# A change to a kernel

A Trainium2 kernel in raw Bass for eight cores. Each change is traced through the code before it is run; then its result is given, and at the end why.

## The inputs

From the reference program:

~~~python
kernel_name = 'mk_seq_preln_d1_jaxref_1024_d74f6b'
def setup_inputs(seed: int = 0):
    np.random.seed(seed)
    _w = jnp.asarray
    def _L0_attn_setup():
        import math
        import jax, jax.numpy as jnp
        import numpy as np
        HEADS = 16
        REL_WINDOW = 128
        key = jax.random.key(seed)
        k1, k2, k3, k4, k5 = jax.random.split(key, 5)
        b, s, d = (2, 2048, 1024)
        hd = d // HEADS
        R = 2 * REL_WINDOW + 1
        return {'x': jax.random.normal(k1, (b, s, d), dtype=jnp.float32), 'Wqkv': jax.random.normal(k2, (3 * d, d), dtype=jnp.float32) * (1.0 / math.sqrt(d)), 'bqkv': jax.random.normal(k3, (3 * d,), dtype=jnp.float32) * 0.02, 'Wr': jax.random.normal(k4, (R, hd), dtype=jnp.float32) * (1.0 / math.sqrt(hd)), 'br': jax.random.normal(k5, (R,), dtype=jnp.float32) * 0.02}
    _L0_attn_in = _L0_attn_setup()
    def _L0_ffn_setup():
        import jax, jax.numpy as jnp
        import numpy as np
        H_DIM, E_DIM = (1024, 512)
        N_SHARED, N_ROUTED, TOP_K = (2, 16, 4)
        B, S = (4, 2048)
        key = jax.random.key(seed)
        ks = jax.random.split(key, 6)
        sc = 1.0 / np.sqrt(H_DIM)
        ec = 1.0 / np.sqrt(E_DIM)
        return {'x': jax.random.normal(ks[0], (B, S, H_DIM), dtype=jnp.float32), 'shared_up': jax.random.uniform(ks[1], (N_SHARED, E_DIM, H_DIM), jnp.float32, -sc, sc), 'shared_down': jax.random.uniform(ks[2], (N_SHARED, H_DIM, E_DIM), jnp.float32, -ec, ec), 'routed_up': jax.random.uniform(ks[3], (N_ROUTED, E_DIM, H_DIM), jnp.float32, -sc, sc), 'routed_down': jax.random.uniform(ks[4], (N_ROUTED, H_DIM, E_DIM), jnp.float32, -ec, ec), 'router_w': jax.random.uniform(ks[5], (N_ROUTED, H_DIM), jnp.float32, -sc, sc)}
    _L0_ffn_in = _L0_ffn_setup()
    _d = {
        "L0_attn_x": _L0_attn_in["x"],
        "L0_attn_Wqkv": _L0_attn_in["Wqkv"],
        "L0_attn_bqkv": _L0_attn_in["bqkv"],
        "L0_attn_Wr": _L0_attn_in["Wr"],
        "L0_attn_br": _L0_attn_in["br"],
        "L0_ffn_shared_up": _L0_ffn_in["shared_up"],
        "L0_ffn_shared_down": _L0_ffn_in["shared_down"],
        "L0_ffn_routed_up": _L0_ffn_in["routed_up"],
        "L0_ffn_routed_down": _L0_ffn_in["routed_down"],
        "L0_ffn_router_w": _L0_ffn_in["router_w"],
    }
    _x0 = _d["L0_attn_x"]
    _d["L0_attn_x"] = jax.random.normal(jax.random.fold_in(jax.random.key(seed), 1), (4, 4096, 1024), dtype=_x0.dtype)
    del _x0
    return _d
~~~

## The kernel

This version passes the check below. Parts that the changes do not touch are left out, as marked.

~~~python
import contextlib
import numpy as np
import ml_dtypes
import concourse.bass as bass
import concourse.mybir as mybir
from concourse.bass_utils import run_bass_kernel_spmd
F32 = mybir.dt.float32
BF16 = mybir.dt.bfloat16
AF = mybir.ActivationFunctionType
ALU = mybir.AluOpType
AX = mybir.AxisListType
BF = ml_dtypes.bfloat16
H, HD, D, S, NQ = 16, 64, 1024, 4096, 2048
NKC, NQT, NE, ED = 32, 16, 18, 512
NG = 32
EPS = 1e-5
MSLACK = 24.0
VR, VL, VO, VB = 0, 1, 2, 3
def band_piece(kc, qt):
    p = (kc if kc != 31 else -1) - qt + 1
    return p if 0 <= p < 3 else None
BAND = (20, 22, 24, 26, 28, 30)
def kc_at(c):
    q4, i = 4 * (c // NKC % 4), c % NKC
    if i in BAND:
        return (q4 - 1 + BAND.index(i)) % NKC
    return (q4 + 5 + i - sum(b < i for b in BAND)) % NKC
def rp_step(g, j):
    return (2 if g == 0 else 22 if g == 1 else (g - 1) * NKC + 13) + 2 * j
def score_banks():
    qk, rp, had, k = {}, {}, [None] * 3, 0
    for c in range(NG * NKC):
        n = 3 if c < (NG - 1) * NKC else 2
        k = k % n
        qk[c] = (k, had[k])
        had[k] = ("exp", c)
        k += 1
        for g in (0, c // NKC + 1):
            for j in range(4):
                if g < NG and rp_step(g, j) == c:
# ... lines 41 to 45 left out
def up_at(th, e, i):
    if e < 2:
        return th * 144 + i // 4 * 8 + e * 4 + i % 4
    return th * 144 + e * 8 + i
def down_at(th, e, i):
    if e < 2:
        return th * 288 + i // 8 * 16 + e * 8 + i % 8
    return th * 288 + e * 16 + i
def q_spans(qblk, kc):
    out = []
    for j in range(4):
        qt = qblk * 4 + j
        if band_piece(kc, qt) is not None:
            v = VB
        elif kc >= 16:
            v = VO
        else:
            v = VR if kc > qt else VL
        if out and out[-1][2] == v:
            out[-1][1] = j + 1
# ... lines 66 to 68 left out
def build_program():
    nc = bass.Bass("TRN2", target_bir_lowering=False)
    es = contextlib.ExitStack()
    din = lambda n, s, dt=F32: nc.dram_tensor(n, s, dt, kind="ExternalInput")
    xT = din("xT", [D, S])
    wqT = din("wqT", [D, D]); wkT = din("wkT", [D, D]); wvT = din("wvT", [D, D])
    bq_i = din("bq", [128, 8]); bk_i = din("bk", [128, 8])
# ... lines 76 to 84 left out
    out_d = nc.dram_tensor("out", [D, NQ], F32, kind="ExternalOutput")
    k_hbm = nc.dram_tensor("k_hbm", [8, 128, S], BF16)
    q_hbm = nc.dram_tensor("q_hbm", [8, 128, NQ], BF16)
    v_hbm = nc.dram_tensor("v_hbm", [NKC, 128, D], BF16)
    e_hbm = nc.dram_tensor("e_hbm", [2, 64, NQ], BF16)
    gate_hbm = nc.dram_tensor("gate_hbm", [2, 16, 1024], BF16)
    rp_hbm = nc.dram_tensor("rp_hbm", [2, 8, 128, 512], BF16)
    sbt = lambda n, s, dt: es.enter_context(nc.sbuf_tensor(n, s, dt))
    x_own = sbt("x_own", [128, 16384], F32)
    big1 = sbt("big1", [128, 24576], BF16)
    f32s = sbt("f32s", [128, 8192], F32)
# ... lines 96 to 98 left out
    edgt = sbt("edgt", [128, 2048], F32)
    ones_bf = sbt("ones_bf", [128, 128], BF16)
    mean_bf = sbt("mean_bf", [128, 128], BF16)
    iden_bf = sbt("iden_bf", [128, 128], BF16)
# ... lines 103 to 110 left out
    wraug = sbt("wraug", [128, 512], BF16)
    scal = sbt("scal", [128, 32], F32)
    scb = sbt("scb", [128, 128], BF16)
    wrt_sb = sbt("wrt_sb", [128, 128], BF16)
    rowbf = sbt("rowbf", [128, 2048], BF16)
    X_B = bass.AP(x_own, 0, [[16384, 128], [1, 16384]]).bitcast(BF16)
    B1_F = bass.AP(big1, 0, [[24576, 128], [1, 24576]]).bitcast(F32)
    F32S_B = bass.AP(f32s, 0, [[8192, 128], [1, 8192]]).bitcast(BF16)
    wq, wk, wv = [X_B[:, i * 8192:(i + 1) * 8192] for i in range(3)]
    xslab = [x_own[:, 12288:16384], B1_F[:, 4096:8192]]
    xlnsl = [big3[:, 0:4096], big3[:, 4096:8192], big1[:, 0:4096]]
    T1 = f32c[:, 0:1024]
    BC1 = f32c[:, 1024:1536]
    BC2 = f32c[:, 1536:2048]
    sqn = f32c[0:64, 2048:4096]
    edg = edgt[0:64, :]
    kst = [bfc[:, i * 512:(i + 1) * 512] for i in range(4)]
    sqr = [bfc[:, 2048 + i * 512:2560 + i * 512] for i in range(4)]
    vstage = [F32S_B[:, 6144 + i * 1024:7168 + i * 1024] for i in range(2)]
    xsq = [F32S_B[:, 8192 + i * 512:8704 + i * 512] for i in range(2)]
    ebf = F32S_B[0:64, 8192:12288]
    kaug = [[big1[:, (b * 2 + hh) * 4096:(b * 2 + hh + 1) * 4096] for hh in range(2)]
            for b in range(2)]
    qaug = [[big1[:, 16384 + (b * 2 + hh) * 2048:16384 + (b * 2 + hh + 1) * 2048]
             for hh in range(2)] for b in range(2)]
    vaug = [F32S_B[:, b * 6144:(b + 1) * 6144] for b in range(2)]
    rpsb = F32S_B[:, 12288:16384]
    pos = [big3[:, b * 3072:(b + 1) * 3072] for b in range(2)]
# ... lines 139 to 152 left out
    MX, SM = route[:, 512:520], route[:, 520:528]
# ... lines 154 to 158 left out
    SP = [es.enter_context(nc.psum_tensor("SP0", [128, 1024], F32)),
          es.enter_context(nc.psum_tensor("SP1", [128, 1024], F32))]
    OA = es.enter_context(nc.psum_tensor("OA", [128, 512], F32))
    OB = es.enter_context(nc.psum_tensor("OB", [128, 512], F32))
    SP.append(es.enter_context(nc.psum_tensor("SP2", [128, 1024], F32)))
    PP = [SP[2][:, 0:512], SP[2][:, 512:1024]]
    qk_bank, rp_bank, st_had = score_banks()
    OO = [OA, OB]
    VP = SP[0]
    UP = [SP[0][:, 0:512], SP[0][:, 512:1024]]
    DN = [SP[1][:, 0:512], SP[1][:, 512:1024], OA[:, :], OB[:, :]]
    NRM = SP[1][0:64, 0:512]
    EDP = SP[1][0:64, 512:1024]
    def sems(names):
        return [es.enter_context(nc.semaphore(n)) for n in names.split()]
    d_const, d_w, d_wk, d_wq, d_wv, d_br, d_xo, d_e = sems(
        "d_const d_w d_wk d_wq d_wv d_br d_xo d_e")
    d_x = sems("d_x0 d_x1")
    d_vst = sems("d_vst0 d_vst1")
    d_kst = sems("d_kst0 d_kst1 d_kst2 d_kst3")
    v_rows0, t_bc0, v_bc0, v_wr2, v_mx, s_sq0, p_ones = sems(
        "v_rows0 t_bc0 v_bc0 v_wr2 v_mx s_sq0 p_ones")
    s_cast, s_sq, t_sq, v_st, v_var, s_rs, v_xln = sems(
        "s_cast s_sq t_sq v_st v_var s_rs v_xln")
    t_pr, s_pr, t_v, v_v, v_sqp, t_nrm, v_nk, s_nq, v_ed, v_km, s_km, v_e = sems(
        "t_pr s_pr t_v v_v v_sqp t_nrm v_nk s_nq v_ed v_km s_km v_e")
    d_k = sems("d_k0 d_k1")
    d_v = sems("d_v0 d_v1")
    d_q = sems("d_q0 d_q1")
    d_er = sems("d_er0 d_er1")
    d_pos = sems("d_pos0 d_pos1")
    d_rpw, t_rp, v_rp, v_patch = sems("d_rpw t_rp v_rp v_patch")
    t_qk, s_exp, t_pv, t_oa, v_oa, v_ob, v_epf = sems("t_qk s_exp t_pv t_oa v_oa v_ob v_epf")
    d_wrt, d_gst, d_out = sems("d_wrt d_gst d_out")
    d_gb = sems("d_gb0 d_gb1")
    d_wu = sems("d_wu0 d_wu1")
    d_wd = sems("d_wd0 d_wd1")
    v_c2, v_q2, s_c2, s_q2, t_s2, v_st2, v_var2, s_rs2, v_x2 = sems(
        "v_c2 v_q2 s_c2 s_q2 t_s2 v_st2 v_var2 s_rs2 v_x2")
    t_lg, v_lg, s_ex, v_g, t_gt, v_gt = sems("t_lg v_lg s_ex v_g t_gt v_gt")
    t_u, s_u, v_ac, t_d, v_d = sems("t_u s_u v_ac t_d v_d")
    pr_base = [16 * s if s < 4 else 64 + 8 * (s - 4) for s in range(9)]
    def sync_x(E, s_i):
        E.dma_start(out=xslab[s_i % 2].rearrange("p (c q) -> p c q", c=8),
                    in_=bass.AP(xT, s_i * 512, [[S, 128], [128 * S, 8], [1, 512]])
                    ).then_inc(d_x[s_i % 2], 16)
    def sync_q_rows(E, g):
        b, ch, q0 = g % 2, g // 4, (g % 4) * 512
        for hh in range(2):
            E.dma_start(out=qaug[b][hh][0:64, :].rearrange("p (v q) -> p v q", v=4),
                        in_=bass.AP(q_hbm, (ch * 128 + hh * 64) * NQ + q0,
                                    [[NQ, 64], [0, 4], [1, 512]])).then_inc(d_q[b], 16)
    def sync_e_store(E, blk):
        E.wait_ge(v_e, blk + 1)
        E.dma_start(out=bass.AP(e_hbm, blk * 512, [[NQ, 64], [64 * NQ, 2], [1, 512]]),
                    in_=ebf.rearrange("p (n q) -> p n q", n=2)[:, :, blk * 512:(blk + 1) * 512]
                    ).then_inc(d_e, 16)
    def sync_e_rows(E, g):
        b, ch, q0 = g % 2, g // 4, (g % 4) * 512
        E.wait_ge(d_e, 16 * min(g + 1, 4))
        for hh in range(2):
            E.dma_start(out=qaug[b][hh][64:66, :].rearrange("p (v q) -> p v q", v=4),
                        in_=bass.AP(e_hbm, (ch * 2 + hh) * NQ + q0,
                                    [[64 * NQ, 2], [16 * NQ, 4], [1, 512]])
                        ).then_inc(d_er[b], 16)
    def sync_pos(E, g):
        b = g % 2
        E.wait_ge(v_rp, 8 * (g + 1))
        E.dma_start(out=bass.AP(rp_hbm, b * 8 * 128 * 512,
                                [[512, 128], [128 * 512, 8], [1, 512]]),
                    in_=rpsb.rearrange("p (n r) -> p n r", n=8)).then_inc(d_rpw, 16)
        E.wait_ge(d_rpw, 16 * (g + 1))
        E.dma_start(out=pos[b].rearrange("p (n k) -> p n k", n=8),
                    in_=bass.AP(rp_hbm, b * 8 * 128 * 512 + 128,
                                [[511, 128], [128 * 512, 8], [1, 384]])
                    ).then_inc(d_pos[b], 16)
    def sync_gates(E, th):
        E.wait_ge(v_gt, 2 * (th + 1))
        E.dma_start(out=gate_hbm.ap()[th], in_=gateT[th]).then_inc(d_gst, 16)
        E.wait_ge(d_gst, 16 * (th + 1))
        for r_i in range(th * 16, th * 16 + 16):
            if r_i >= 2:
                E.wait_ge(v_ac, 8 * (r_i - 1))
            E.dma_start(out=gbc[r_i % 2], in_=bass.AP(gate_hbm, r_i * 1024, [[0, 128], [1, 1024]])
                        ).then_inc(d_gb[r_i % 2], 16)
    def sync_program(E):
        sync_x(E, 0)
        for dst, s in ((iden_bf[:, :], iden_i.ap()), (iota_sb[:, :], iota_i.ap()),
                       (nbr[:, :], nbr_i.ap()),
                       (hsel[:, :].rearrange("p (f c) -> p f c", f=8), hsel_i.ap()),
                       (bq_sb[:, :], bq_i.ap()), (bk8_sb[:, :], bk_i.ap()),
                       (f32c[0:1, 2048:3072], bv_row.ap()),
                       (bedge[0:64, :], bedge_i.ap()),
                       (f32c[0:1, 3072:3584], brpad_i.ap())):
            E.dma_start(out=dst, in_=s).then_inc(d_const, 16)
        sync_x(E, 1)
        E.wait_ge(v_rows0, 1)
        E.dma_start(out=wraug[66:67, :], in_=rowbf[0:1, 1024:1536]).then_inc(d_br, 16)
        E.dma_start(out=wraug[67:68, :], in_=rowbf[0:1, 1536:2048]).then_inc(d_br, 16)
        E.wait_ge(v_xln, 1)
        sync_x(E, 2)
        for s_i in range(8):
            for j in range(pr_base[s_i + 1] - pr_base[s_i]):
                g = pr_base[s_i] + j
                hbm = k_hbm if j < 8 else q_hbm
                E.wait_ge(s_pr, g + 1)
                E.dma_start(out=hbm.ap()[j % 8, :, s_i * 512:(s_i + 1) * 512],
                            in_=kst[g % 4]).then_inc(d_kst[g % 4], 16)
            if s_i == 1:
                E.wait_ge(d_kst[0], 16 * 3)
                E.wait_ge(p_ones, 1)
                sync_q_rows(E, 0)
            for tc in range(4):
                kc = s_i * 4 + tc
                if s_i == 7 and tc == 2:
                    sync_e_store(E, 0)
                E.wait_ge(v_v, 2 * kc + 2)
                E.dma_start(out=v_hbm.ap()[kc], in_=vstage[kc % 2]).then_inc(d_vst[kc % 2], 16)
                if tc == 2 and s_i + 3 < 8:
                    E.wait_ge(v_xln, s_i + 2)
                    sync_x(E, s_i + 3)
                if s_i == 7 and tc == 2:
                    sync_e_rows(E, 0)
        E.wait_ge(d_kst[0], 16 * 7)
        sync_q_rows(E, 1)
        sync_e_store(E, 1)
        E.wait_ge(t_v, 64)
        for c in range(8):
            E.dma_start(out=x_own[:, c * 2048:(c + 1) * 2048],
                        in_=xT.ap()[c * 128:(c + 1) * 128, 0:2048]).then_inc(d_xo, 16)
        sync_e_rows(E, 1)
        sync_pos(E, 0)
        sync_e_store(E, 2)
        sync_e_store(E, 3)
        sync_pos(E, 1)
        for i in range(4):
            E.wait_ge(d_kst[i], 16 * 24)
        for g in range(1, NG - 1):
            E.wait_ge(t_qk, NKC * g)
            sync_q_rows(E, g + 1)
            sync_e_rows(E, g + 1)
            sync_pos(E, g + 1)
        for th in range(2):
            if th == 0:
                sync_gates(E, 0)
            for i in range(16):
                c, jp = i // 2, i % 2
                q0 = th * 1024 + jp * 512
                E.wait_ge(v_d, down_at(th, NE - 1, i) + 1)
                E.dma_start(out=out_d.ap()[c * 128:(c + 1) * 128, q0:q0 + 512],
                            in_=x_own[:, c * 2048 + q0:c * 2048 + q0 + 512]).then_inc(d_out, 16)
            if th == 0:
                sync_gates(E, 1)
        E.wait_ge(d_out, 16 * 32)
    def gpsimd_k_load(E, ch):
        for hh in range(2):
            E.dma_start(out=kaug[ch % 2][hh][0:64, :],
                        in_=k_hbm.ap()[ch, hh * 64:(hh + 1) * 64, :]).then_inc(d_k[ch % 2], 16)
    def gpsimd_v_load(E, ch, lo, hi):
        va = vaug[ch % 2].rearrange("p (k c) -> p k c", c=192)
        for hh in range(2):
            E.dma_start(out=va[:, lo:hi, hh * 128:hh * 128 + 64],
                        in_=bass.AP(v_hbm, lo * 128 * D + ch * 128 + hh * 64,
                                    [[D, 128], [128 * D, hi - lo], [1, 64]])
                        ).then_inc(d_v[ch % 2], 16)
    def gpsimd_program(E):
        E.dma_start(out=wraug[0:64, :], in_=wrpadT.ap()).then_inc(d_w, 16)
        E.dma_start(out=wedge[:, :].rearrange("p (f c) -> p f c", f=8),
                    in_=wedge_i.ap()).then_inc(d_w, 16)
        E.dma_start(out=wrt_sb[:, :].rearrange("p (c r) -> p c r", c=8),
                    in_=bass.AP(wrtT, 0, [[16, 128], [128 * 16, 8], [1, 16]])).then_inc(d_wrt, 16)
        for dst, src, sem in ((wk, wkT, d_wk), (wq, wqT, d_wq), (wv, wvT, d_wv)):
            for c in range(8):
                E.dma_start(out=dst[:, c * 1024:(c + 1) * 1024],
                            in_=src.ap()[c * 128:(c + 1) * 128, :]).then_inc(sem, 16)
        E.memset(big1[64:68, 16384:24576], 1.0)
        E.drain()
        E.memset(vaug[0].rearrange("p (k c) -> p k c", c=192)[:, :, 64:128], 1.0)
        E.drain().then_inc(p_ones, 1)
        E.wait_ge(t_v, 48)
        E.memset(big1[64:66, 0:8192], 1.0)
        E.drain().then_inc(p_ones, 1)
        E.wait_ge(v_xln, 8)
        E.memset(big1[64:66, 8192:16384], 1.0)
        E.drain().then_inc(p_ones, 1)
        E.wait_ge(d_vst[0], 16 * 14)
        E.wait_ge(d_vst[1], 16 * 14)
        gpsimd_v_load(E, 0, 0, 28)
        E.wait_ge(d_kst[0], 16 * 23)
        gpsimd_k_load(E, 0)
        E.wait_ge(d_vst[0], 16 * 16)
        E.wait_ge(d_vst[1], 16 * 16)
        gpsimd_v_load(E, 0, 28, 32)
        for i in range(4):
            E.wait_ge(d_kst[i], 16 * 24)
        E.wait_ge(d_e, 64)
        E.memset(vaug[1].rearrange("p (k c) -> p k c", c=192)[:, :, 64:128], 1.0)
        E.drain().then_inc(p_ones, 1)
        for ch in range(1, 8):
            if ch >= 2:
                E.wait_ge(t_pv, 4 * NKC * (ch - 1))
            gpsimd_k_load(E, ch)
            gpsimd_v_load(E, ch, 0, 32)
        for th in range(2):
            for e in range(NE):
                n = th * NE + e
                if n == 0:
                    E.wait_ge(t_pv, 28 * NKC)
                elif n == 1:
                    E.wait_ge(d_rpw, 16 * NG)
                    E.wait_ge(v_patch, 16)
                else:
                    E.wait_ge(t_u, up_at((n - 2) // NE, (n - 2) % NE, 7) + 1)
                E.dma_start(out=wup[e % 2].rearrange("p (c q) -> p c q", c=8),
                            in_=bass.AP(wupT, e * D * ED, [[ED, 128], [128 * ED, 8], [1, ED]])
                            ).then_inc(d_wu[e % 2], 16)
                if n == 0:
                    E.wait_ge(t_qk, 31 * NKC)
                elif n == 1:
                    E.wait_ge(t_pv, NG * NKC)
                else:
                    E.wait_ge(t_d, down_at((n - 2) // NE, (n - 2) % NE, 15) + 1)
                E.dma_start(out=wdn[e % 2].rearrange("p (c q) -> p c q", c=4),
                            in_=bass.AP(wdnT, e * D * ED, [[D, 128], [128 * D, 4], [1, D]])
                            ).then_inc(d_wd[e % 2], 16)
    def mm(E, dst, lhsT, rhs, start, stop):
        return E.matmul(dst, lhsT, rhs, start=start, stop=stop, skip_group_check=True)
# ... lines 386 to 402 left out
    def tensor_stats(E, s_i, c):
        n = s_i * 8 + c
        if c == 0 and s_i:
            E.wait_ge(v_st, s_i)
        E.wait_ge(s_cast, n + 1)
        mm(E, OA[:, :], mean_bf[:, :], xlnsl[s_i % 3][:, c * 512:(c + 1) * 512], c == 0, c == 7)
        E.wait_ge(s_sq, n + 1)
        mm(E, OB[:, :], mean_bf[:, :], xsq[c % 2], c == 0, c == 7).then_inc(t_sq, 1)
    def tensor_bank(E, had):
        if had is not None and had[0] == "exp":
            E.wait_ge(s_exp, had[1] + 1)
        elif had is not None:
            E.wait_ge(v_rp, had[1] * 8 + had[2] * 2 + 2)
    def tensor_rp(E, g, jr):
        k, had = rp_bank[g, jr]
        tensor_bank(E, had)
        for r in (2 * jr, 2 * jr + 1):
            j = r % 4
            mm(E, SP[k][:, r % 2 * 512:r % 2 * 512 + 257],
               qaug[g % 2][r // 4][0:68, VB * 512 + j * 128:VB * 512 + (j + 1) * 128],
               wraug[0:68, 128:385], True, True).then_inc(t_rp, 1)
    def tensor_qk(E, c):
        g, kc = c // NKC, kc_at(c)
        b, qblk = g % 2, g % 4
        spans = q_spans(qblk, kc)
        k, had = qk_bank[c]
        tensor_bank(E, had)
        for hh in range(2):
            k_t = kaug[(g // 4) % 2][hh][0:66, kc * 128:(kc + 1) * 128]
            bank = SP[k][:, hh * 512:(hh + 1) * 512]
            for lo, hi, v in spans:
                r = mm(E, bank[:, lo * 128:hi * 128], k_t,
                       qaug[b][hh][0:66, v * 512 + lo * 128:v * 512 + hi * 128],
                       True, v != VB)
                if v == VB:
                    for j in range(lo, hi):
                        col = (hh * 4 + j) * 384 + band_piece(kc, qblk * 4 + j) * 128
                        r = mm(E, bank[:, j * 128:(j + 1) * 128], pos[b][:, col:col + 128],
                               iden_bf[:, :], False, j == hi - 1)
        r.then_inc(t_qk, 1)
    def tensor_pv(E, c):
        g, i, kc = c // NKC, c % NKC, kc_at(c)
        E.wait_ge(s_exp, c + 1)
        va = vaug[(g // 4) % 2]
        if c % (4 * NKC) == 0:
            p = c // (4 * NKC)
            E.wait_ge(d_v[p % 2], 32 * (p // 2 + 1) + (32 if p % 2 == 0 else 0))
        for hh in range(2):
            if i == 0 and g:
                E.wait_ge(v_oa if hh == 0 else v_ob, g)
            r = mm(E, OO[hh][:, :], va[:, kc * 192 + hh * 64:kc * 192 + hh * 64 + 128],
                   pch[c % 4][:, hh * 512:(hh + 1) * 512], i == 0, i == NKC - 1)
            if hh == 0 and i == NKC - 1:
                r.then_inc(t_oa, 1)
        r.then_inc(t_pv, 1)
    def tensor_stats2(E, blk, c):
        n = blk * 8 + c
        E.wait_ge(v_c2 if blk < 2 else s_c2, n % 16 + 1)
        mm(E, PP[0], mean_bf[:, :],
           xln2[blk // 2][:, c * 1024 + blk % 2 * 512:c * 1024 + blk % 2 * 512 + 512],
           c == 0, c == 7)
        E.wait_ge(v_q2 if blk < 2 else s_q2, n % 16 + 1)
        mm(E, PP[1], mean_bf[:, :], xsqe[c % 4], c == 0, c == 7).then_inc(t_s2, 1)
    def tensor_logits(E, th):
        for tc in range(8):
            for dc in range(8):
                r = mm(E, PP[0][:, tc * 16:(tc + 1) * 16],
                       xln2[th][:, dc * 1024 + tc * 128:dc * 1024 + (tc + 1) * 128],
                       wrt_sb[:, dc * 16:(dc + 1) * 16], dc == 0, dc == 7)
        r.then_inc(t_lg, 1)
    def tensor_gates(E, th):
        E.wait_ge(v_g, th + 1)
        for tc in range(8):
            r = mm(E, PP[tc // 4][0:16, tc % 4 * 128:(tc % 4 + 1) * 128],
                   scb[:, tc * 16:(tc + 1) * 16], iden_bf[:, :], True, True)
        r.then_inc(t_gt, 1)
    def tensor_up(E, th, e, i):
        ec, jp = (i % 4, i // 4) if e < 2 else (i // 2, i % 2)
        n, u = th * NE + e, up_at(th, e, i)
        if i == 0:
            E.wait_ge(d_wu[e % 2], 16 * (n // 2 + 1))
        if u >= 2:
            E.wait_ge(s_u, u - 1)
        for dc in range(8):
            r = mm(E, UP[u % 2], wup[e % 2][:, dc * 512 + ec * 128:dc * 512 + (ec + 1) * 128],
                   xln2[th][:, dc * 1024 + jp * 512:dc * 1024 + (jp + 1) * 512],
                   dc == 0, dc == 7)
        r.then_inc(t_u, 1)
# ... lines 491 to 509 left out
    def tensor_program(E):
        E.wait_ge(v_rows0, 1)
        for jp in range(2):
            mm(E, VP[:, jp * 512:(jp + 1) * 512], ones_bf[0:1, :],
               rowbf[0:1, jp * 512:(jp + 1) * 512], True, True)
        mm(E, PP[0][0:64, :], ones_bf[0:1, 0:64], rowbf[0:1, 1024:1536], True, True)
        E.wait_ge(v_wr2, 1)
        mm(E, PP[1][0:64, :], ones_bf[0:64, 0:64], sqr[0][0:64, :],
           True, True).then_inc(t_bc0, 1)
        E.wait_ge(v_bc0, 1)
        for c in range(8):
            tensor_stats(E, 0, c)
        for s_i in range(8):
# ... lines 523 to 527 left out
            for u in range(n_g + 8):
# ... lines 529 to 541 left out
                else:
# ... lines 543 to 549 left out
                    for dc in range(8):
                        r = mm(E, VP[:, jp * 512:(jp + 1) * 512],
                               x_s[:, dc * 512 + tc * 128:dc * 512 + (tc + 1) * 128],
                               wv[:, dc * 1024 + jp * 512:dc * 1024 + (jp + 1) * 512],
                               dc == 0, dc == 7)
                    r.then_inc(t_v, 1)
                    if h and s_i + 2 < 8:
                        tensor_stats(E, s_i + 2, h - 1)
# ... lines 558 to 566 left out
        E.wait_ge(d_br, 32)
        for c in range(NG * NKC):
            g, i, kc = c // NKC, c % NKC, kc_at(c)
            qblk, ch = g % 4, g // 4
            if i == 0:
                E.wait_ge(d_q[g % 2], 32 * (g // 2 + 1))
                E.wait_ge(d_er[g % 2], 32 * (g // 2 + 1))
                if qblk == 0:
                    E.wait_ge(p_ones, 2 if ch == 0 else 4)
                    E.wait_ge(d_k[ch % 2], 32 * (ch // 2 + 1))
            if i == BAND[0]:
                E.wait_ge(d_pos[g % 2], 16 * (g // 2 + 1))
            if qblk == 0 and kc == 31:
                E.wait_ge(v_patch, 2 * ch + 1)
            if qblk == 3 and kc == 16:
                E.wait_ge(v_patch, 2 * ch + 2)
            tensor_qk(E, c)
            for gr in (0, g + 1):
# ... lines 585 to 598 left out
            if c >= 3 and not (g and i == 3):
                if g and i == 4:
                    tensor_pv(E, c - 4)
                tensor_pv(E, c - 3)
        for c in range(NG * NKC - 3, NG * NKC):
            tensor_pv(E, c)
        for th in range(2):
# ... lines 606 to 651 left out
    def vector_rp(E, g):
        for r in range(8):
            n = g * 8 + r
            E.wait_ge(t_rp, n + 1)
            if r == 0 and g:
                E.wait_ge(d_rpw, 16 * g)
            lg = SP[rp_bank[g, r // 2][0]][:, r % 2 * 512:r % 2 * 512 + 257]
            E.tensor_copy(rpsb[:, r * 512 + 128:r * 512 + 385], lg)
            E.tensor_copy(rpsb[:, r * 512:r * 512 + 128], lg[:, 0:1].to_broadcast([128, 128]))
            E.tensor_copy(rpsb[:, r * 512 + 385:(r + 1) * 512],
                          lg[:, 256:257].to_broadcast([128, 127]))
            E.drain().then_inc(v_rp, 1)
    def vector_patch(E, g):
        if g % 4 in (0, 3):
            j, p, ecol, col = (0, 0, 384, 0) if g % 4 == 0 else (3, 2, 128, 1)
            E.drain()
            for hh in range(2):
                E.tensor_copy(scal[:, 24 + hh:25 + hh],
                              rpsb[:, (hh * 4 + j) * 512 + ecol:(hh * 4 + j) * 512 + ecol + 1])
            E.drain()
            E.wait_ge(d_pos[g % 2], 16 * (g // 2 + 1))
            for hh in range(2):
                at = (hh * 4 + j) * 384 + p * 128
                E.tensor_scalar(ptmp, pos[g % 2][:, at:at + 128], scal[:, 24 + hh:25 + hh],
                                nbr[:, col:col + 1], ALU.subtract, ALU.mult)
                E.drain()
                E.tensor_scalar(pos[g % 2][:, at:at + 128], ptmp, scal[:, 24 + hh:25 + hh],
                                None, ALU.add)
                E.drain()
            E.drain().then_inc(v_patch, 1)
    def vector_ln(E, s_i, k):
        b = s_i % 2
        if k == 0:
            E.wait_ge(t_sq, (s_i + 1) * 8)
            E.tensor_copy(BC1, OA[:, :])
            E.drain()
            E.tensor_mul(BC2, BC1, BC1)
            E.drain()
        elif k == 1:
            E.tensor_sub(BC2, OB[:, :], BC2)
            E.drain().then_inc(v_st, 1)
            E.tensor_scalar(BC2, BC2, 1.0, EPS, ALU.mult, ALU.add)
            E.drain()
        elif k == 2:
            E.reciprocal(BC2[:, 0:256], BC2[:, 0:256])
        elif k == 3:
            E.reciprocal(BC2[:, 256:512], BC2[:, 256:512])
            E.drain().then_inc(v_var, 1)
        else:
            c = (k - 4) // 2 * 2
            t3 = T1.rearrange("p (c q) -> p c q", c=2)
            if k % 2 == 0:
                E.tensor_sub(t3, xslab[b][:, c * 512:(c + 2) * 512].rearrange(
                    "p (c q) -> p c q", c=2), BC1.unsqueeze(1).to_broadcast([128, 2, 512]))
                E.drain()
            else:
                if k == 5:
                    E.wait_ge(s_rs, s_i + 1)
                E.tensor_mul(xlnsl[s_i % 3][:, c * 512:(c + 2) * 512].rearrange(
                    "p (c q) -> p c q", c=2), t3, BC2.unsqueeze(1).to_broadcast([128, 2, 512]))
                E.drain()
                if k == 11:
                    E.drain().then_inc(v_xln, 1)
    def vector_bias_rows(E, blk):
        lo, hi = blk * 512, (blk + 1) * 512
        ET = f32c[0:64, lo:hi]
        E.tensor_scalar(ET, sqn[:, lo:hi], scal[0:64, 18:19], scal[0:64, 5:6], ALU.mult, ALU.add)
        E.drain()
        E.tensor_sub(ET, edg[:, lo:hi], ET)
        E.drain()
        E.tensor_copy(ebf[:, lo:hi], ET)
        E.drain()
        E.tensor_sub(ebf[:, 2048 + lo:2048 + hi], ET, ebf[:, lo:hi])
        E.drain().then_inc(v_e, 1)
    def vector_finish(E, g):
        E.reciprocal(rec[0:64, :], osb[0][64:128, :])
        E.reciprocal(rec[64:128, :], osb[1][0:64, :])
        E.drain()
        E.tensor_mul(onm[0:64, :], osb[0][0:64, :], rec[0:64, :])
        E.tensor_mul(onm[64:128, :], osb[1][64:128, :], rec[64:128, :])
        E.drain()
        if g == 0:
            E.wait_ge(d_xo, 8 * 16)
        dst = x_own[:, (g // 4) * 2048 + (g % 4) * 512:(g // 4) * 2048 + (g % 4) * 512 + 512]
        E.tensor_add(dst, dst, onm)
        E.drain().then_inc(v_epf, 1)
    def vector_out(E, g):
        E.wait_ge(t_oa, g + 1)
        E.tensor_copy(osb[0], OA[:, :]).then_inc(v_oa, 1)
        E.wait_ge(t_pv, NKC * (g + 1))
        E.tensor_copy(osb[1], OB[:, :]).then_inc(v_ob, 1)
        E.drain()
    def vector_cast2(E, blk, lo, hi):
        for c in range(lo, hi):
            n = blk * 8 + c
            x_c = x_own[:, c * 2048 + blk * 512:c * 2048 + (blk + 1) * 512]
            E.tensor_copy(xln2[0][:, c * 1024 + blk * 512:c * 1024 + (blk + 1) * 512],
                          x_c).then_inc(v_c2, 1)
            if n >= 4:
                E.wait_ge(t_s2, n - 3)
            E.tensor_mul(xsqe[c % 4], x_c, x_c).then_inc(v_q2, 1)
    def vector_ln2(E, blk, k):
        if k == 0:
# ... lines 755 to 758 left out
            E.drain()
        elif k == 1:
            E.tensor_sub(BC2e[blk], PP[1], BC2e[blk])
            E.drain().then_inc(v_st2, 1)
            E.tensor_scalar(BC2e[blk], BC2e[blk], 1.0, EPS, ALU.mult, ALU.add)
            E.drain()
        elif k == 2:
            E.reciprocal(BC2e[blk][:, 0:256], BC2e[blk][:, 0:256])
        elif k == 3:
            E.reciprocal(BC2e[blk][:, 256:512], BC2e[blk][:, 256:512])
            E.drain().then_inc(v_var2, 1)
        else:
            c = (k - 4) // 2 * 2
            t3 = T1e.rearrange("p (c q) -> p c q", c=2)
            x3 = x_own[:, :].rearrange("p (c q) -> p c q", c=8)
            o3 = xln2[blk // 2].rearrange("p (c q) -> p c q", c=8)
            if k % 2 == 0:
# ... lines 776 to 786 left out
    def vector_route(E, th, k):
        wide = lambda a: a.unsqueeze(2).to_broadcast([128, 8, 16])
        if k == 0:
# ... lines 790 to 794 left out
            E.drain().then_inc(v_lg, 1)
        elif k == 1:
            E.wait_ge(s_ex, th + 1)
            E.reduce_sum(SM, W1, axis=AX.X)
# ... lines 799 to 805 left out
            E.drain()
        elif k < 6:
            E.reduce_max(MX, W0, axis=AX.X)
            E.drain()
            E.tensor_tensor(W2, W0, wide(MX), ALU.is_ge)
            E.drain()
            E.tensor_scalar(W2, W2, 1e30, -1e30, ALU.mult, ALU.add)
            E.drain()
            E.tensor_sub(W2, W2, iota_sb[:, :].unsqueeze(1).to_broadcast([128, 8, 16]))
# ... lines 815 to 819 left out
            E.tensor_add(KEEP, KEEP, W2)
            E.scalar_tensor_tensor(W0, W2, -1e30, W0, ALU.mult, ALU.add)
            E.drain()
        else:
# ... lines 824 to 827 left out
    def vector_gateT(E, th):
        E.wait_ge(t_gt, th + 1)
        for jp in range(2):
            E.tensor_copy(gateT[th][:, jp * 512:(jp + 1) * 512],
                          PP[jp][0:16, :]).then_inc(v_gt, 1)
    def vector_act(E, th, e, i):
        ec, jp = i // 2, i % 2
        n, r_i = th * NE + e, th * 16 + e - 2
        if i == 0:
            E.wait_ge(d_gb[r_i % 2], 16 * (r_i // 2 + 1))
            if n >= 2:
                E.wait_ge(t_d, down_at((n - 2) // NE, (n - 2) % NE, 15) + 1)
        E.wait_ge(s_u, up_at(th, e, i) + 1)
        E.tensor_mul(act[e % 2][:, ec * 1024 + jp * 512:ec * 1024 + (jp + 1) * 512],
                     gel[(r_i * 8 + i) % 4], gbc[r_i % 2][:, jp * 512:(jp + 1) * 512]
                     ).then_inc(v_ac, 1)
    def vector_down(E, th, e, i):
        hc, jp = (i % 8, i // 8) if e < 2 else (i // 2, i % 2)
        d = down_at(th, e, i)
        at = hc * 2048 + th * 1024 + jp * 512
        E.wait_ge(t_d, d + 1)
        E.tensor_add(x_own[:, at:at + 512], x_own[:, at:at + 512], DN[d % 4]).then_inc(v_d, 1)
    def vector_program(E):
        E.wait_ge(d_const, 9 * 16)
        E.memset(ones_bf[:, :], 1.0)
        E.memset(mean_bf[:, :], 1.0 / 1024)
        E.memset(wraug[64:68, :], 0.0)
        E.tensor_scalar(bk8_sb[:, :], bk8_sb[:, :], 0.125, None, ALU.mult)
        E.tensor_copy(rowbf[0:1, 0:1024], f32c[0:1, 2048:3072])
        E.tensor_copy(rowbf[0:1, 1024:1536], f32c[0:1, 3072:3584])
# ... lines 858 to 865 left out
        E.tensor_copy(f32c[0:64, 0:512], PP[0][0:64, :])
        E.reduce_max(scal[0:64, 0:1], PP[1][0:64, 128:385], axis=AX.X)
        E.drain().then_inc(v_mx, 1)
        E.tensor_scalar(f32c[0:64, 512:1024], f32c[0:64, 0:512], -1.0, None, ALU.mult)
        E.drain()
        E.tensor_max(f32c[0:64, 512:1024], f32c[0:64, 512:1024], f32c[0:64, 0:512])
        E.drain()
        E.reduce_max(scal[0:64, 3:4], f32c[0:64, 640:897], axis=AX.X)
        E.drain()
        E.tensor_scalar(scal[0:64, 5:6], scal[0:64, 3:4], -MSLACK, None, ALU.add)
        E.drain().then_inc(v_bc0, 1)
        for k in range(12):
            vector_ln(E, 0, k)
        for s_i in range(8):
            n_g = pr_base[s_i + 1] - pr_base[s_i]
            for u in range(n_g + 8):
                if u == 11:
                    E.wait_ge(t_nrm, pr_base[s_i] + 8)
                    E.reduce_max(scal[0:64, 8 + s_i:9 + s_i], NRM, axis=AX.X
                                 ).then_inc(v_nk, 1)
                    if s_i == 7:
                        E.drain()
                        E.reduce_max(scal[0:64, 16:17], scal[0:64, 8:16], axis=AX.X)
                        E.drain().then_inc(v_km, 1)
                        E.wait_ge(s_km, 1)
                        E.tensor_add(scal[0:64, 18:19], scal[0:64, 17:18], scal[0:64, 2:3])
                        E.drain()
                        E.wait_ge(s_nq, 4)
                        vector_bias_rows(E, 0)
                if u == 19 and n_g == 16:
                    E.wait_ge(t_nrm, pr_base[s_i] + 16)
                    E.tensor_scalar(edg[:, s_i * 512:(s_i + 1) * 512], EDP, bedge[0:64, 0:1],
                                    None, ALU.add).then_inc(v_ed, 1)
                if u < n_g:
                    g = pr_base[s_i] + u
                    E.wait_ge(s_pr, g + 1)
                    if g >= 4:
                        E.wait_ge(t_nrm, g - 3)
                    E.tensor_mul(sqr[g % 4], kst[g % 4], kst[g % 4]).then_inc(v_sqp, 1)
                else:
                    h = u - n_g
                    kc, jp = s_i * 4 + h // 2, h % 2
                    E.wait_ge(t_v, s_i * 8 + h + 1)
                    if kc >= 2:
                        E.wait_ge(d_vst[kc % 2], 16 * (kc // 2))
                    E.tensor_add(vstage[kc % 2][:, jp * 512:(jp + 1) * 512],
                                 VP[:, jp * 512:(jp + 1) * 512],
                                 bVbc[:, jp * 512:(jp + 1) * 512]).then_inc(v_v, 1)
                k = u - 9 if s_i == 0 else u
                if s_i + 1 < 8 and 0 <= k < 12:
                    vector_ln(E, s_i + 1, k)
        vector_bias_rows(E, 1)
        vector_rp(E, 0)
        vector_bias_rows(E, 2)
        vector_bias_rows(E, 3)
        for g in range(NG - 2):
            if g == 0:
                vector_patch(E, 0)
            vector_rp(E, g + 1)
            vector_patch(E, g + 1)
            vector_out(E, g)
            vector_finish(E, g)
        vector_rp(E, NG - 1)
        E.wait_ge(t_qk, 28 * NKC)
        vector_cast2(E, 0, 0, 4)
        vector_out(E, NG - 2)
        vector_cast2(E, 0, 4, 8)
        for k in range(4):
            vector_ln2(E, 0, k)
# ... lines 935 to 979 left out
    def scalar_stats(E, s_i, c):
        n = s_i * 8 + c
        if c == 0:
            E.wait_ge(d_x[s_i % 2], 16 * (s_i // 2 + 1))
            if s_i >= 3:
                E.wait_ge(t_v, 8 * (s_i - 2))
        x_c = xslab[s_i % 2][:, c * 512:(c + 1) * 512]
        E.copy(xlnsl[s_i % 3][:, c * 512:(c + 1) * 512], x_c).then_inc(s_cast, 1)
        if n >= 2:
            E.wait_ge(t_sq, n - 1)
        E.square(xsq[c % 2], x_c).then_inc(s_sq, 1)
    def scalar_rstd(E, s_i):
        E.wait_ge(v_var, s_i + 1)
        E.sqrt(BC2, BC2).then_inc(s_rs, 1)
    def scalar_cast2(E, blk):
        for c in range(8):
            n = blk * 8 + c
            x_c = x_own[:, c * 2048 + blk * 512:c * 2048 + (blk + 1) * 512]
            E.copy(xln2[1][:, c * 1024 + blk % 2 * 512:c * 1024 + blk % 2 * 512 + 512],
                   x_c).then_inc(s_c2, 1)
            E.wait_ge(t_s2, n - 3)
            E.square(xsqe[c % 4], x_c).then_inc(s_q2, 1)
    def scalar_rstd2(E, blk):
        E.wait_ge(v_var2, blk + 1)
        E.sqrt(BC2e[blk], BC2e[blk]).then_inc(s_rs2, 1)
    def scalar_route(E, th):
        E.wait_ge(v_lg, th + 1)
        E.activation(W1, W0, AF.Exp).then_inc(s_ex, 1)
    def scalar_gelu(E, th, e, i):
        ec, jp = (i % 4, i // 4) if e < 2 else (i // 2, i % 2)
# ... lines 1010 to 1021 left out
    def scalar_program(E):
        E.wait_ge(v_mx, 1)
        E.sqrt(scal[0:64, 2:3], scal[0:64, 0:1]).then_inc(s_sq0, 1)
        E.wait_ge(d_const, 9 * 16)
        for c in range(8):
            scalar_stats(E, 0, c)
        scalar_rstd(E, 0)
        for s_i in range(8):
# ... lines 1030 to 1036 left out
                if s_i == 0 and j == 14:
                    scalar_rstd(E, 1)
                if 0 < s_i < 7 and j == 5:
                    scalar_rstd(E, s_i + 1)
                E.wait_ge(t_pr, g + 1)
                if g >= 4:
                    E.wait_ge(d_kst[g % 4], 16 * (g // 4))
                    E.wait_ge(t_nrm, g - 3)
                if g == 0:
                    E.wait_ge(v_rows0, 1)
                E.activation(kst[g % 4], PP[g % 2][:, :], AF.Identity, bias=bias[:, fc:fc + 1],
                             scale=0.125 if j < 8 else 1.0).then_inc(s_pr, 1)
            for c in range(8):
                if s_i + 2 < 8:
                    scalar_stats(E, s_i + 2, c)
                if n_g == 16 and c == 4:
                    E.wait_ge(t_nrm, pr_base[s_i] + 16)
                    E.sqrt(sqn[:, s_i * 512:(s_i + 1) * 512], NRM).then_inc(s_nq, 1)
        E.wait_ge(v_km, 1)
        E.sqrt(scal[0:64, 17:18], scal[0:64, 16:17]).then_inc(s_km, 1)
        for c in range(NG * NKC):
            E.wait_ge(t_qk, c + 1)
            if c >= 4:
                E.wait_ge(t_pv, c - 3)
            E.activation(pch[c % 4], SP[qk_bank[c][0]][:, :], AF.Exp).then_inc(s_exp, 1)
            if c == (NG - 1) * NKC + 17:
                scalar_rstd2(E, 0)
        scalar_rstd2(E, 1)
        for th in range(2):
            for i in range(4):
                scalar_gelu(E, th, 0, i)
            for i in range(4):
                scalar_gelu(E, th, 1, i)
            if th == 0:
                scalar_route(E, 0)
            for e in range(2):
                for i in range(4, 8):
                    scalar_gelu(E, th, e, i)
            for e in range(2, NE):
                if th == 0 and e in (7, 11):
                    scalar_rstd2(E, 2 if e == 7 else 3)
# ... lines 1078 to 1091 left out
_CACHE = {}
def _prep_core_inputs(inputs, c):
# ... lines 1094 to 1096 left out
    if key not in _CACHE:
        Wqkv = np.asarray(inputs["L0_attn_Wqkv"]).reshape(16, 3, 64, 1024)
        WQ = Wqkv[:, 0].reshape(1024, 1024)
        WK = Wqkv[:, 1].reshape(1024, 1024)
        WV = Wqkv[:, 2].reshape(1024, 1024)
# ... lines 1102 to 1148 left out
    d = {k: v for k, v in shared.items() if k not in ("WrT", "br")}
    d.update(xT=xTc, wedge=wedge, bedge=bedge, nbr=nbr)
    return d
_NC = None
def kernel(**inputs):
    global _NC
    in_maps = [_prep_core_inputs(inputs, c) for c in range(8)]
    if _NC is None:
        _NC = build_program()
# ... lines 1158 to 1166 left out
~~~

## The check

Each version is built for the chip and then run in the instruction-level simulator with its race detector on. The run must end, and the outputs must be finite and agree with the reference within bounds. A version can fail by a data race, a semaphore race, a deadlock, NaN or inf, wrong values, a read of memory that it has not written, or a refusal by the build. The simulator fills memory that was never written with NaN and refuses most reads of bytes that still belong to an earlier tile.

## Change 1, to the kernel above

~~~diff
--- before.py
+++ after.py
@@ -184,6 +184,7 @@
         "t_pr s_pr t_v v_v v_sqp t_nrm v_nk s_nq v_ed v_km s_km v_e")
     d_k = sems("d_k0 d_k1")
     d_v = sems("d_v0 d_v1")
+    d_va = sems("d_va0 d_va1 d_va2")
     d_q = sems("d_q0 d_q1")
     d_er = sems("d_er0 d_er1")
     d_pos = sems("d_pos0 d_pos1")
@@ -232,6 +233,11 @@
                     in_=bass.AP(rp_hbm, b * 8 * 128 * 512 + 128,
                                 [[511, 128], [128 * 512, 8], [1, 384]])
                     ).then_inc(d_pos[b], 16)
+    def sync_x_own(E, c):
+        if c:
+            E.wait_ge(d_xo, 16 * c)
+        E.dma_start(out=x_own[:, c * 2048:(c + 1) * 2048],
+                    in_=xT.ap()[c * 128:(c + 1) * 128, 0:2048]).then_inc(d_xo, 16)
     def sync_gates(E, th):
         E.wait_ge(v_gt, 2 * (th + 1))
         E.dma_start(out=gate_hbm.ap()[th], in_=gateT[th]).then_inc(d_gst, 16)
@@ -282,12 +288,10 @@
         E.wait_ge(d_kst[0], 16 * 7)
         sync_q_rows(E, 1)
         sync_e_store(E, 1)
-        E.wait_ge(t_v, 64)
-        for c in range(8):
-            E.dma_start(out=x_own[:, c * 2048:(c + 1) * 2048],
-                        in_=xT.ap()[c * 128:(c + 1) * 128, 0:2048]).then_inc(d_xo, 16)
         sync_e_rows(E, 1)
         sync_pos(E, 0)
+        E.wait_ge(t_v, 64)
+        sync_x_own(E, 0)
         sync_e_store(E, 2)
         sync_e_store(E, 3)
         sync_pos(E, 1)
@@ -297,6 +301,8 @@
             E.wait_ge(t_qk, NKC * g)
             sync_q_rows(E, g + 1)
             sync_e_rows(E, g + 1)
+            if g % 4 == 2 and g < 28:
+                sync_x_own(E, g // 4 + 1)
             sync_pos(E, g + 1)
         for th in range(2):
             if th == 0:
@@ -314,13 +320,13 @@
         for hh in range(2):
             E.dma_start(out=kaug[ch % 2][hh][0:64, :],
                         in_=k_hbm.ap()[ch, hh * 64:(hh + 1) * 64, :]).then_inc(d_k[ch % 2], 16)
-    def gpsimd_v_load(E, ch, lo, hi):
+    def gpsimd_v_load(E, ch, lo, hi, sem):
         va = vaug[ch % 2].rearrange("p (k c) -> p k c", c=192)
         for hh in range(2):
             E.dma_start(out=va[:, lo:hi, hh * 128:hh * 128 + 64],
                         in_=bass.AP(v_hbm, lo * 128 * D + ch * 128 + hh * 64,
                                     [[D, 128], [128 * D, hi - lo], [1, 64]])
-                        ).then_inc(d_v[ch % 2], 16)
+                        ).then_inc(sem, 16)
     def gpsimd_program(E):
         E.dma_start(out=wraug[0:64, :], in_=wrpadT.ap()).then_inc(d_w, 16)
         E.dma_start(out=wedge[:, :].rearrange("p (f c) -> p f c", f=8),
@@ -335,6 +341,9 @@
         E.drain()
         E.memset(vaug[0].rearrange("p (k c) -> p k c", c=192)[:, :, 64:128], 1.0)
         E.drain().then_inc(p_ones, 1)
+        E.wait_ge(d_vst[0], 16 * 8)
+        E.wait_ge(d_vst[1], 16 * 8)
+        gpsimd_v_load(E, 0, 0, 16, d_va[0])
         E.wait_ge(t_v, 48)
         E.memset(big1[64:66, 0:8192], 1.0)
         E.drain().then_inc(p_ones, 1)
@@ -343,12 +352,12 @@
         E.drain().then_inc(p_ones, 1)
         E.wait_ge(d_vst[0], 16 * 14)
         E.wait_ge(d_vst[1], 16 * 14)
-        gpsimd_v_load(E, 0, 0, 28)
+        gpsimd_v_load(E, 0, 16, 28, d_va[1])
         E.wait_ge(d_kst[0], 16 * 23)
         gpsimd_k_load(E, 0)
         E.wait_ge(d_vst[0], 16 * 16)
         E.wait_ge(d_vst[1], 16 * 16)
-        gpsimd_v_load(E, 0, 28, 32)
+        gpsimd_v_load(E, 0, 28, 32, d_va[2])
         for i in range(4):
             E.wait_ge(d_kst[i], 16 * 24)
         E.wait_ge(d_e, 64)
@@ -358,7 +367,7 @@
             if ch >= 2:
                 E.wait_ge(t_pv, 4 * NKC * (ch - 1))
             gpsimd_k_load(E, ch)
-            gpsimd_v_load(E, ch, 0, 32)
+            gpsimd_v_load(E, ch, 0, 32, d_v[ch % 2])
         for th in range(2):
             for e in range(NE):
                 n = th * NE + e
@@ -443,10 +452,12 @@
     def tensor_pv(E, c):
         g, i, kc = c // NKC, c % NKC, kc_at(c)
         E.wait_ge(s_exp, c + 1)
-        va = vaug[(g // 4) % 2]
-        if c % (4 * NKC) == 0:
-            p = c // (4 * NKC)
-            E.wait_ge(d_v[p % 2], 32 * (p // 2 + 1) + (32 if p % 2 == 0 else 0))
+        ch = g // 4
+        va = vaug[ch % 2]
+        if c < NKC and kc in (5, 16, 28):
+            E.wait_ge(d_va[(5, 16, 28).index(kc)], 32)
+        if c % (4 * NKC) == 0 and ch:
+            E.wait_ge(d_v[ch % 2], 32 * ((ch + 1) // 2))
         for hh in range(2):
             if i == 0 and g:
                 E.wait_ge(v_oa if hh == 0 else v_ob, g)
@@ -712,17 +723,23 @@
                 E.drain()
                 if k == 11:
                     E.drain().then_inc(v_xln, 1)
-    def vector_bias_rows(E, blk):
+    def vector_bias_rows(E, blk, steps=range(4)):
         lo, hi = blk * 512, (blk + 1) * 512
         ET = f32c[0:64, lo:hi]
-        E.tensor_scalar(ET, sqn[:, lo:hi], scal[0:64, 18:19], scal[0:64, 5:6], ALU.mult, ALU.add)
-        E.drain()
-        E.tensor_sub(ET, edg[:, lo:hi], ET)
-        E.drain()
-        E.tensor_copy(ebf[:, lo:hi], ET)
-        E.drain()
-        E.tensor_sub(ebf[:, 2048 + lo:2048 + hi], ET, ebf[:, lo:hi])
-        E.drain().then_inc(v_e, 1)
+        for k in steps:
+            if k == 0:
+                E.tensor_scalar(ET, sqn[:, lo:hi], scal[0:64, 18:19], scal[0:64, 5:6],
+                                ALU.mult, ALU.add)
+                E.drain()
+            elif k == 1:
+                E.tensor_sub(ET, edg[:, lo:hi], ET)
+                E.drain()
+            elif k == 2:
+                E.tensor_copy(ebf[:, lo:hi], ET)
+                E.drain()
+            else:
+                E.tensor_sub(ebf[:, 2048 + lo:2048 + hi], ET, ebf[:, lo:hi])
+                E.drain().then_inc(v_e, 1)
     def vector_finish(E, g):
         E.reciprocal(rec[0:64, :], osb[0][64:128, :])
         E.reciprocal(rec[64:128, :], osb[1][0:64, :])
@@ -730,8 +747,8 @@
         E.tensor_mul(onm[0:64, :], osb[0][0:64, :], rec[0:64, :])
         E.tensor_mul(onm[64:128, :], osb[1][64:128, :], rec[64:128, :])
         E.drain()
-        if g == 0:
-            E.wait_ge(d_xo, 8 * 16)
+        if g % 4 == 0:
+            E.wait_ge(d_xo, 16 * (g // 4 + 1))
         dst = x_own[:, (g // 4) * 2048 + (g % 4) * 512:(g // 4) * 2048 + (g % 4) * 512 + 512]
         E.tensor_add(dst, dst, onm)
         E.drain().then_inc(v_epf, 1)
@@ -891,7 +908,6 @@
                         E.tensor_add(scal[0:64, 18:19], scal[0:64, 17:18], scal[0:64, 2:3])
                         E.drain()
                         E.wait_ge(s_nq, 4)
-                        vector_bias_rows(E, 0)
                 if u == 19 and n_g == 16:
                     E.wait_ge(t_nrm, pr_base[s_i] + 16)
                     E.tensor_scalar(edg[:, s_i * 512:(s_i + 1) * 512], EDP, bedge[0:64, 0:1],
@@ -911,6 +927,8 @@
                     E.tensor_add(vstage[kc % 2][:, jp * 512:(jp + 1) * 512],
                                  VP[:, jp * 512:(jp + 1) * 512],
                                  bVbc[:, jp * 512:(jp + 1) * 512]).then_inc(v_v, 1)
+                if s_i == 7 and 11 <= u < 15:
+                    vector_bias_rows(E, 0, [u - 11])
                 k = u - 9 if s_i == 0 else u
                 if s_i + 1 < 8 and 0 <= k < 12:
                     vector_ln(E, s_i + 1, k)
@@ -1054,6 +1072,7 @@
                     E.sqrt(sqn[:, s_i * 512:(s_i + 1) * 512], NRM).then_inc(s_nq, 1)
         E.wait_ge(v_km, 1)
         E.sqrt(scal[0:64, 17:18], scal[0:64, 16:17]).then_inc(s_km, 1)
+        E.activation(scal[0:1, 20:21], ones_bf[0:1, 0:1], AF.Exp)
         for c in range(NG * NKC):
             E.wait_ge(t_qk, c + 1)
             if c >= 4:
~~~

### Trace

1. Hunks, in order.
   - New semaphores `d_va0..2`.
   - New `sync_x_own(E, c)`: one 2048-column piece of `x_own` per call, with a wait on `d_xo >= 16*c` when `c > 0`.
   - `sync_program`: the eight `x_own` loads become piece 0 after `sync_pos(E, 0)`, and pieces 1 to 7 inside the group loop.
   - `gpsimd_v_load` takes a semaphore; the first `vaug[0]` load is split into `[0,16)`, `[16,28)`, `[28,32)` on `d_va[0..2]`. Loads for `ch >= 1` stay on `d_v[ch % 2]`.
   - `tensor_pv`: waits on `d_va` at kc 5, 16, 28 in group 0, and a new `d_v` formula.
   - `vector_bias_rows` takes `steps`; block 0 is spread over u = 11..14 of slab 7.
   - `vector_finish`: `d_xo` wait per chunk.
   - `scalar_program`: one extra Exp into `scal[0:1, 20:21]`.

2. Coverage of `x_own`. `if g % 4 == 2 and g < 28` fires at g = 2, 6, 10, 14, 18, 22, 26, giving c = 1..7, and piece 0 is explicit. `vector_finish(4c)` waits `d_xo >= 16*(c+1)`: 16 at g = 0, 32 at g = 4, 128 at g = 28. Could different increments meet these values? Piece c is issued only after `d_xo` holds the full 16*c, so one DMA at most is in flight on that semaphore. The Trainium skill (DMA: Bandwidth & Descriptors) states that only the full 16 means all of a DMA's data landed; the chain respects this.

3. Bytes under `x_own`. Weights `wq, wk, wv` cover fp32 columns 0:12288 and `xslab[0]` covers 12288:16384. `E.wait_ge(t_v, 64)` still precedes piece 0 on the sync queue, and later pieces follow it there. The same wait covers the last V product; the overwrite comes later than before. Does moving `sync_pos(E, 0)` ahead of it create a cycle? `sync_pos(0)` needs `v_rp >= 8`, which comes from `vector_rp(0)`, not from `d_xo`. Closed.

4. Block-0 bias rows. Slab 7 has `n_g` = 8, so u runs 0..15. Step 3 at u = 14 raises `v_e` to 1. The sync queue waits for that in `sync_e_store(E, 0)` before storing kc 30. Can vector reach u = 14 without that store? At u = 14, h = 6, kc = 31, it waits `d_vst[1] >= 16*15`, which is the store of kc 29, issued at tc = 1. At u = 12, kc = 30 needs `d_vst[0] >= 240`, the store of kc 28. Both precede the blocked sync point, so no cycle. `ET` is `f32c[0:64, 0:512]`; `vector_ln` does not run in slab 7, so `T1` is idle. Each step drains before the next.

5. Early V load. `d_vst[0]` and `d_vst[1]` at 128 mean eight stores each, kc 0..15; the reuse wait `d_vst[kc % 2] >= 16*(kc//2)` before each refill keeps those counts exact. At 224 each, kc 0..27 are stored. Offsets `lo*128*D` and widths 16, 12, 4 match. The target `F32S_B[:, 0:6144]` ends where `vstage` starts at 6144. Lines 139 to 152 are hidden, but the early ones memset into the middle 64 columns of every 192-column block suggests the area is already reserved. `p_ones` 1 is raised before the new gpsimd wait, so the sync wait for it in slab 1 is met.

6. New `d_v` formula. ch 1: `d_v[1] >= 32`. ch 2: `32*(3//2)` = 32 on `d_v[0]`, its first use now. ch 3: 64. ch 4: 64. ch 7: 128. Even chunks no longer count chunk 0, matching its move to `d_va`. Each wait equals all loads so far on that slot.

7. Group-0 V waits, run by hand. `kc_at(c)` for c < 32 has q4 = 0. Outside `BAND` it gives 5 + i minus the number of band entries below i; inside it gives `(BAND.index(i) - 1) % 32`.
   - i = 0..19: kc 5..24.
   - i = 20: `(0 - 1) % 32` = 31.
   - i = 21: 25. i = 22: 0. i = 23: 26. i = 24: 1. i = 25: 27. i = 26: 2. i = 27: 28. i = 28: 3. i = 29: 29. i = 30: 4. i = 31: 30.

   kc 5 at i = 0 takes `d_va[0]`, covering 5..15 and later 0..4. kc 16 at i = 11 takes `d_va[1]`, covering 16..27. kc 28 at i = 27 takes `d_va[2]`, meant for 28..31. But kc 31 is consumed at c = 20, seven steps before that wait.

8. Does anything else order the `[28,32)` load before `tensor_pv(20)`? The matmul reads `va[:, 31*192 + hh*64 : ... + 128]`, whose columns include 64 written by the DMA with `d_va[2]`.
   - PE waits at c = 0 include `d_k[0] >= 32`. That is the K load, issued before the `[28,32)` load on the gpsimd queue, so its completion says nothing of the later one.
   - `p_ones` is waited to 2 for ch 0; 4 is raised after the load is issued and is needed only for ch 1.
   - `qblk == 0 and kc == 31` waits `v_patch >= 1`: vector patch, then `d_pos`, then sync and `rp_hbm`; none of those waits on `d_va`.
   - `s_exp`, `d_q`, `d_er` come from scalar and sync, again without `d_va`.

   In the old code `d_v[0] >= 64` at c = 0 covered both loads; that wait is gone for chunk 0. Lines 558 to 566 and 585 to 598 are hidden, but the diff leaves them alone and `d_va` is a new name, so they cannot wait on it.

9. How would it show? The K load is needed at c = 0, and the last V load follows it once the final `vstage` stores complete. Twenty score chunks and the patch chain lie between, so the bytes have probably landed by then and the values would be right. The missing order remains on every schedule: a DMA write and a PE read of the same SBUF bytes, with the first wait on its semaphore at c = 27.

10. The extra Exp. Input `ones_bf[0:1, 0:1]` was memset by vector long before and scalar has already waited on later vector work. Column 20 of `scal` is not among the printed uses (0, 2, 3, 5, 8..18, 24, 25). SBUF to SBUF on ScalarE is legal.

11. Weighing. The `x_own` chain, bias split, `d_v` counts and added activation hold. The split V load does not: kc 31 is read at c = 20 and its piece is awaited only at kc 28, c = 27. A NaN or unwritten read would need the load to be very late, so an unordered DMA write against a PE read is the first expected report. The forecast is a data race on `vaug[0]`.

Verdict before the run: it fails with a data race (chance of passing: 4 in 100).

### Result

The version failed with a data race.

~~~text
RaceCondition: Single-core race (core 0)
READ(f32s) without proper synchronization with prior op WRITE(f32s) that updates d_va2 to 16, but this READ only waited on d_va2 >= 0. The prior op is SDMA packets on SWDGE queue 0 (qPoolDynamic) engines 0,1,2,3,4,5,6,7,8,9,10,11,12,13,14,15 (#33 on engine 0).
Prior Instruction I-862 :  PL DMACopy out=[dt.bfloat16@f32s_set+5376:[[16384, 128], [192, 4], [1, 64]]] in=[dt.bfloat16@v_hbm_set+3670016:[[1024, 128], [131072, 4], [1, 64]]] queue=qPoolDynamic mode=Copy oob_is_err=True cce_op=AluOpType.bypass single_packet=False ant_dge_precooked=False  update:S[d_va2]+=16
Current Instruction I-3178 :  PE Matmult out=[dt.float32@OA_set:[[512, 128], [1, 512]]] in=[dt.bfloat16@bfc_set:[[4096, 128], [1, 512]], dt.bfloat16@f32s_set+5952:[[16384, 128], [1, 128]]] start_tensor_calc=False stop_tensor_calc=False tile_size=(128, 128) tile_position=(0, 0) 
~~~

## Trying a fix

Step 7 found this: I-862 writes from f32s_set+5376, which is 28*192, and raises d_va2; I-3178 reads f32s_set+5952, which is 31*192, at c = 20. The wait belongs at kc 31, the first chunk of the [28,32) piece that group 0 consumes.

~~~diff
--- before.py
+++ after.py
@@ -455,6 +455,6 @@
         ch = g // 4
         va = vaug[ch % 2]
-        if c < NKC and kc in (5, 16, 28):
-            E.wait_ge(d_va[(5, 16, 28).index(kc)], 32)
+        if c < NKC and kc in (5, 16, 31):
+            E.wait_ge(d_va[(5, 16, 31).index(kc)], 32)
         if c % (4 * NKC) == 0 and ch:
             E.wait_ge(d_v[ch % 2], 32 * ((ch + 1) // 2))
~~~

The wait for 32 on d_va[2] now precedes kc 31 at c = 20, and kc 28, 29 and 30 follow at c = 27, 29 and 31. The load waits only for stored V chunks, so the earlier wait closes no cycle. The first waits at c = 0 and 11 stay right. A second fault in the moved x_own loads or bias rows could remain, but their counts and order hold on recount. Chance of passing: 90 in 100.

The patched version passed the check.

The patched version passed the check; it was not run on a chip. The patch cures the fault and gives up only the seven chunks of slack, c = 20 to 26. No other printed place needs mending. The forecast's "The load waits only for stored V chunks" is false: the Pool queue first waits also for `t_v`, `v_xln` and `d_kst[0]`. None of these needs a PV product, so no cycle follows.

## Why change 1 failed

The rule that decides the case comes from the Trainium skill (DMA: Bandwidth & Descriptors): of the counts of a DMA's semaphore, only the full one means that its data has landed. Before change 1, `d_v[0]` had to reach 32 + 32 = 64 at c = 0, which covered both chunk-0 loads before any PV product. Change 1 put the wait for the `[28,32)` piece at c = 27, while its kc 31 is read at c = 20, so a chip could multiply stale bytes if the load were late (not run).

The trace in hindsight. The forecast was right. Step 7 decided it, by listing the whole order of kc and finding 31 at c = 20 against a wait at c = 27; step 8 excluded other ordering.

Two side remarks are false. Step 9, "Twenty score chunks": `tensor_pv(E, c - 3)` puts PV 20 after score chunk 23, so twenty-four lie before it. Step 8, "needed only for ch 1": `2 if ch == 0 else 4` waits for 4 at every ch from 1 to 7.

Step 5 on the space under `vaug[0]` and step 10 on column 20 rested on printed uses with lines left out; the patched version keeps both and passes, which settles them for the checker. Step 9's lateness estimate was not run.

To carry over. When one load is split into pieces with a semaphore each, list the consumer's real visiting order and check that each piece's wait stands at or before the first block visited in it, which need not be its lowest index.
